# A change to a kernel

A Trainium2 kernel in Tile. Each change is traced through the code before it is run; then its result is given, and at the end why.

## The reference

~~~python
import numpy as np
import jax
import jax.numpy as jnp
def _softmax(x, axis=-1):
    return jax.nn.softmax(x, axis=axis)
def _gelu(x):
    return jax.nn.gelu(x, approximate=True)
def _silu(x):
    return jax.nn.silu(x)
def _sigmoid(x):
    return jax.nn.sigmoid(x)
def _layernorm(x, axis=-1, eps=1e-05):
    m = jnp.mean(x, axis=axis, keepdims=True)
    v = jnp.var(x, axis=axis, keepdims=True)
    return (x - m) / jnp.sqrt(v + eps)
def _scatter_add(tgt, idx, src, axis=0):
    return tgt.at[idx].add(src)
def _segment_sum(src, seg, n):
    return jax.ops.segment_sum(src, seg, n)
kernel_name = 'mk_xattn_seq_d1_seqx_r2_34e14f'
def setup_inputs(seed: int=0):
    np.random.seed(seed)
    _w = jnp.asarray
    def _rec_inputs():
        import jax
        import jax.numpy as jnp
        _rk = jax.random.key(seed)
        x = -0.0003929 + 0.9999 * jax.random.normal(jax.random.fold_in(_rk, 1), (8, 512, 1024), jnp.float32)
        _lenS = 512 - jax.random.randint(jax.random.fold_in(_rk, 7), (8,), 0, max(1, 512 // 4) + 1, jnp.int32)
        _lenS2 = 512 - jax.random.randint(jax.random.fold_in(_rk, 8), (8,), 0, max(1, 512 // 4) + 1, jnp.int32)
        _ctx_2048P = jax.random.normal(jax.random.fold_in(_rk, 11), (8, 16, 1024), jnp.float32)
        _ctx_2048c = jax.random.dirichlet(jax.random.fold_in(_rk, 511), 0.3 * jnp.ones((16,), jnp.float32), (8, 512))
        _ctx_2048t = jnp.einsum('bsk,bkd->bsd', _ctx_2048c, _ctx_2048P)
        _ctx_2048t = _ctx_2048t * jax.lax.rsqrt(jnp.mean(jnp.square(_ctx_2048t)) + 1e-12) * 0.953939
        ctx_2048 = -8.57375e-05 + 0.999917 * (_ctx_2048t + 0.3 * jax.random.normal(jax.random.fold_in(_rk, 611), (8, 512, 1024), jnp.float32))
        _validS = jnp.arange(512)[None, :] < _lenS[:, None]
        _validS2 = jnp.arange(512)[None, :] < _lenS2[:, None]
        _causal = jnp.tril(jnp.ones((512, 512), dtype=bool))
        mask_BxS2_bf1 = jnp.ones((8, 512), dtype=bool)
        return (x, ctx_2048, mask_BxS2_bf1)
    x, ctx_2048, mask_BxS2_bf1 = _rec_inputs()
    def _L0_xattn_setup():
        import jax, jax.numpy as jnp
        import numpy as np
        HIDDEN = 1024
        HEADS = 16
        HEAD_DIM = HIDDEN // HEADS
        LN_EPS = 1e-05
        GATE_INIT = 0.5
        def _layer_norm(x, gamma, beta):
            mu = jnp.mean(x, axis=-1, keepdims=True)
            var = jnp.mean(jnp.square(x - mu), axis=-1, keepdims=True)
            return (x - mu) * jax.lax.rsqrt(var + LN_EPS) * gamma + beta
        key = jax.random.key(seed)
        ks = jax.random.split(key, 8)
        B, T_TEXT, T_AUDIO = (4, 1024, 750)
        s = 0.02
        return {'hidden_states': jax.random.normal(ks[0], (B, T_TEXT, HIDDEN), jnp.float32), 'audio_kv': jax.random.normal(ks[1], (B, T_AUDIO, HIDDEN), jnp.float32), 'audio_attention_mask': jnp.ones((B, T_AUDIO), dtype=bool), 'Wq': jax.random.normal(ks[2], (HIDDEN, HIDDEN), jnp.float32) * s, 'Wk': jax.random.normal(ks[3], (HIDDEN, HIDDEN), jnp.float32) * s, 'Wv': jax.random.normal(ks[4], (HIDDEN, HIDDEN), jnp.float32) * s, 'Wo': jax.random.normal(ks[5], (HIDDEN, HIDDEN), jnp.float32) * s, 'ln_gamma': jnp.ones((HIDDEN,), jnp.float32), 'ln_beta': jnp.zeros((HIDDEN,), jnp.float32), 'gate': jnp.array([GATE_INIT], jnp.float32)}
    _L0_xattn_all = _L0_xattn_setup()
    _L0_xattn_in = {k: v for k, v in _L0_xattn_all.items() if k in ('Wq', 'Wk', 'Wv', 'Wo', 'ln_gamma', 'ln_beta', 'gate')}
    del _L0_xattn_all
    return {'x': x, 'ctx_2048': ctx_2048, 'mask_BxS2_bf1': mask_BxS2_bf1, 'L0_xattn_Wq': _L0_xattn_in['Wq'], 'L0_xattn_Wk': _L0_xattn_in['Wk'], 'L0_xattn_Wv': _L0_xattn_in['Wv'], 'L0_xattn_Wo': _L0_xattn_in['Wo'], 'L0_xattn_ln_gamma': _L0_xattn_in['ln_gamma'], 'L0_xattn_ln_beta': _L0_xattn_in['ln_beta'], 'L0_xattn_gate': _L0_xattn_in['gate']}
def reference(x, ctx_2048, mask_BxS2_bf1, L0_xattn_Wq, L0_xattn_Wk, L0_xattn_Wv, L0_xattn_Wo, L0_xattn_ln_gamma, L0_xattn_ln_beta, L0_xattn_gate):
    import jax
    import jax.numpy as jnp
    def _L0_xattn_ref(hidden_states, audio_kv, audio_attention_mask, Wq, Wk, Wv, Wo, ln_gamma, ln_beta, gate):
        import jax, jax.numpy as jnp
        import numpy as np
        HIDDEN = 1024
        HEADS = 16
        HEAD_DIM = HIDDEN // HEADS
        LN_EPS = 1e-05
        GATE_INIT = 0.5
        def _layer_norm(x, gamma, beta):
            mu = jnp.mean(x, axis=-1, keepdims=True)
            var = jnp.mean(jnp.square(x - mu), axis=-1, keepdims=True)
            return (x - mu) * jax.lax.rsqrt(var + LN_EPS) * gamma + beta
        B, Tt, D = hidden_states.shape
        Ta = audio_kv.shape[1]
        scale = HEAD_DIM ** (-0.5)
        a = _layer_norm(audio_kv, ln_gamma, ln_beta)
        Q = (hidden_states @ Wq.T).reshape(B, Tt, HEADS, HEAD_DIM).transpose(0, 2, 1, 3)
        K = (a @ Wk.T).reshape(B, Ta, HEADS, HEAD_DIM).transpose(0, 2, 1, 3)
        V = (a @ Wv.T).reshape(B, Ta, HEADS, HEAD_DIM).transpose(0, 2, 1, 3)
        scores = jnp.einsum('bhtd,bhsd->bhts', Q, K) * scale
        mask = audio_attention_mask[:, None, None, :]
        scores = jnp.where(mask, scores, jnp.float32(-jnp.inf))
        attn = jax.nn.softmax(scores, axis=-1)
        out = jnp.einsum('bhts,bhsd->bhtd', attn, V)
        out = out.transpose(0, 2, 1, 3).reshape(B, Tt, D)
        out = out @ Wo.T
        return hidden_states + jnp.tanh(gate) * out
    x = _L0_xattn_ref(x, ctx_2048, mask_BxS2_bf1, L0_xattn_Wq, L0_xattn_Wk, L0_xattn_Wv, L0_xattn_Wo, L0_xattn_ln_gamma, L0_xattn_ln_beta, L0_xattn_gate)
    return x
_drawn_inputs = setup_inputs
def setup_inputs(seed=0):
    import zlib
    import numpy as np
    out = dict(_drawn_inputs(seed))
    spreads = {'L0_xattn_ln_gamma': (1.0, 0.6), 'L0_xattn_ln_beta': (0.0, 0.428)}
    factors = {'L0_xattn_Wq': 4.139, 'L0_xattn_Wk': 4.16}
    for name, (base, spread) in spreads.items():
        noise = np.random.default_rng([zlib.crc32(name.encode()), seed]).standard_normal(out[name].shape)
        drawn = base * np.exp(spread * noise) if base else spread * noise
        out[name] = jnp.asarray(drawn.astype(out[name].dtype))
    for name, factor in factors.items():
        out[name] = (out[name] * factor).astype(out[name].dtype)
    return out
~~~

## The kernel

This version passes the check below.

~~~python
from contextlib import ExitStack
import concourse.bass as bass
import concourse.tile as tile
from concourse import mybir
from concourse.masks import make_identity
from concourse._compat import with_exitstack
FP = mybir.dt.float32
FR = mybir.dt.float32r
U8 = mybir.dt.uint8
AF = mybir.ActivationFunctionType
ALU = mybir.AluOpType
PSUM = bass.MemoryType.PSUM
B, T, S, D, H = 8, 512, 512, 1024, 16
NC = D // 128
NP = H // 2
BIG = 3.0e38
ADD, SUB = ALU.add, ALU.subtract
ASIDE = {1: (ADD, ((0, 0), (1, 1))), 2: (ADD, ((1, 0), (1, 1))), 3: (None, ((0, 0),)), 4: (None, ((1, 1),)),
         5: (ADD, ((0, 0), (0, 1))), 6: (SUB, ((1, 0), (0, 0))), 7: (SUB, ((0, 1), (1, 1)))}
BSIDE = {1: (ADD, ((0, 0), (1, 1))), 2: (None, ((0, 0),)), 3: (SUB, ((0, 1), (1, 1))), 4: (SUB, ((1, 0), (0, 0))),
         5: (None, ((1, 1),)), 6: (ADD, ((0, 0), (0, 1))), 7: (ADD, ((1, 0), (1, 1)))}
ORDER = (1, 2, 5, 3, 6, 4, 7)
EARLY, LATE = ORDER[:4], ORDER[4:]
SPLIT = ((0, 0), (0, 1), (1, 0))
@with_exitstack
def tile_cross_attention(
    ctx: ExitStack,
    tc: tile.TileContext,
    x: bass.AP,
    xT: bass.AP,
    c: bass.AP,
    mask: bass.AP,
    wq: bass.AP,
    wk: bass.AP,
    wv: bass.AP,
    wo: bass.AP,
    gamma: bass.AP,
    beta: bass.AP,
    gate: bass.AP,
    out: bass.AP,
):
    nc = tc.nc
    const = ctx.enter_context(tc.tile_pool(name="const", bufs=1))
    wpool = ctx.enter_context(tc.tile_pool(name="w", bufs=8))
    wraw = ctx.enter_context(tc.tile_pool(name="wraw", bufs=3))
    ident = const.tile([128, 128], FP)
    make_identity(nc, ident)
    gam = const.tile([128, NC], FP)
    bet = const.tile([128, NC], FP)
    nc.sync.dma_start(out=gam, in_=gamma)
    nc.sync.dma_start(out=bet, in_=beta)
    tg = const.tile([128, 1], FP)
    nc.sync.dma_start(out=tg, in_=gate.partition_broadcast(128))
    nc.scalar.activation(tg, tg, AF.Tanh)
    neghalf = const.tile([128, 1], FP)
    nc.vector.memset(neghalf, -0.5)
    ad = [tc.dram_tile([128, NC, S], FP, name=f"ad{b}") for b in range(B)]
    kd = [[tc.dram_tile([64, 2, 2, S], FR, name=f"kd{b}_{p}") for p in range(NP)] for b in range(B)]
    vd = [tc.dram_tile([128, NP, 4, 256], FR, name=f"vd{b}") for b in range(B)]
    od = [tc.dram_tile([128, NP, T], FP, name=f"od{b}") for b in range(B)]
    def split(hi, lo, src, scale=None):
        if scale is None:
            nc.scalar.copy(hi, src)
            nc.vector.tensor_tensor(lo, src, hi, SUB)
        else:
            nc.scalar.mul(hi, src, scale)
            nc.vector.scalar_tensor_tensor(lo, src, scale, hi, ALU.mult, SUB)
    def raw_block(src, kb, ob, n):
        raw = wraw.tile([128, 512], FP, name="wr", tag="wr")
        nc.sync.dma_start(out=raw, in_=src[kb * 4 + n, :, bass.ts(ob, 512)])
        return raw
    def load_weight(src, scale):
        w = wpool.tile([128, 2, D], FR, name="w", tag="w")
        for h in range(2):
            raw = wraw.tile([128, 512], FP, name="wr", tag="wr")
            nc.sync.dma_start(out=raw, in_=src[:, bass.ts(h, 512)])
            split(w[:, 0, bass.ts(h, 512)], w[:, 1, bass.ts(h, 512)], raw, scale)
        return w
    def weight_side(pool, block, sign, blocks, half, eng):
        w = pool.tile([128, 2, 2, 512], FR, name="w", tag="w")
        for n in range(2):
            r = [block(kb, ob, half * 2 + n) for kb, ob in blocks]
            if len(r) == 2:
                t = wraw.tile([128, 512], FP, name="ws", tag="ws", bufs=2)
                eng.tensor_tensor(t, r[0], r[1], sign)
                r = [t]
            split(w[:, 0, n, :], w[:, 1, n, :], r[0])
        return w
    def data_side(pool, tmp, raw, m, eng):
        sign, blocks = ASIDE[m]
        r = [raw[:, kb * 4:kb * 4 + 4, bass.ts(sb, 128)] for sb, kb in blocks]
        if len(r) == 2:
            t = tmp.tile([128, 4, 128], FP, name="sa", tag="sa")
            eng.tensor_tensor(t, r[0], r[1], sign)
            r = [t]
        a = pool.tile([128, 2, 4, 128], FR, name="sw", tag="sw")
        split(a[:, 0], a[:, 1], r[0])
        return a
    def take(m, ps, t, new, emit):
        if m in (1, 2, 5):
            t[m] = new(m)
            nc.scalar.copy(t[m], ps)
            if m != 1:
                nc.gpsimd.tensor_tensor(t[1], t[1], t[m], SUB)
            return
        n, row, col = {3: (5, 0, 1), 6: (5, 1, 1), 4: (2, 1, 0), 7: (2, 0, 0)}[m]
        nc.vector.tensor_tensor(t[n], ps, t[n], ADD)
        emit(row, col, t[n])
        if m in (3, 4):
            nc.gpsimd.tensor_tensor(t[n], t[n], t[1], ADD)
    def products(b, ws, pools, raws, emit, weight=None, between=None):
        swp, tmp, tpool, psum, ahead = pools
        items = [(m, q) for m in ORDER for q in range(2)]
        sides, t = {}, [{}, {}]
        def build(k):
            if k < len(items):
                m, q = items[k]
                sides[k] = data_side(swp, tmp, raws[q], m, nc.vector if m == 1 else nc.gpsimd)
            if k == len(items) - 1:
                raws.clear()
        for k in range(ahead):
            build(k)
        for k, (m, q) in enumerate(items):
            if weight and q == 0:
                weight(m)
            ps = psum.tile([128, 512], FP, name="bank", tag="bank")
            a = sides.pop(k)
            for n in range(4):
                w = ws[m][n // 2]
                for e, (l, h) in enumerate(SPLIT):
                    nc.tensor.matmul(ps, a[:, l, n, :], w[:, h, n % 2, :],
                                     start=n == 0 and e == 0, stop=n == 3 and e == 2)
            build(k + ahead)
            if between:
                between(k)
            take(m, ps, t[q], lambda i: tpool.tile([128, 512], FP, name=f"m{i}", tag=f"m{i}"),
                 lambda row, col, src: emit(b, q, row, col, src))
    wvs, wks, wqs, wos = {}, {}, [], {}
    with ExitStack() as es:
        wx = es.enter_context(tc.tile_pool(name="wx", bufs=6))
        def pool_of(m):
            return wpool if m in EARLY else wx
        with ExitStack() as es1:
            cp = es1.enter_context(tc.tile_pool(name="ctx", bufs=2))
            rp = es1.enter_context(tc.tile_pool(name="ar", bufs=2))
            tmp = es1.enter_context(tc.tile_pool(name="sa", bufs=2))
            tpool = es1.enter_context(tc.tile_pool(name="t", bufs=2))
            vst = es1.enter_context(tc.tile_pool(name="vst", bufs=2))
            sm = es1.enter_context(tc.tile_pool(name="smA", bufs=4))
            ptr = es1.enter_context(tc.tile_pool(name="ptr", bufs=2, space=PSUM))
            psum = es1.enter_context(tc.tile_pool(name="pv", bufs=6, space=PSUM))
            raws = {}
            def normalise(b, st):
                q, h = divmod(st, 2)
                ct = cp.tile([128, D], FP, name="ct", tag="ct")
                nc.sync.dma_start(out=ct, in_=c[b, bass.ts(st, 128), :])
                stats = sm.tile([128, 2, 6], FP, name="st")
                nc.vector.bn_stats(stats[:, 0, :], ct[:, 0:512])
                nc.vector.bn_stats(stats[:, 1, :], ct[:, 512:1024])
                mv = sm.tile([128, 2], FP, name="mv")
                nc.vector.bn_aggr(mv, stats)
                rs = sm.tile([128, 2], FP, name="rs")
                nc.vector.tensor_scalar(rs[:, 0:1], mv[:, 0:1], -1.0, None, ALU.mult)
                nc.vector.tensor_scalar(rs[:, 1:2], mv[:, 1:2], 1e-5, None, ALU.add)
                nc.gpsimd.tensor_tensor(rs[:, 1:2], rs[:, 1:2], neghalf, ALU.pow)
                (nc.vector if b == 0 else nc.gpsimd).tensor_scalar(ct, ct, rs[:, 0:1], rs[:, 1:2], ADD, ALU.mult)
                if h == 0:
                    raws.setdefault(b, {})[q] = rp.tile([128, NC, 256], FP, name="ar", tag="ar")
                raw = raws[b][q]
                for g in range(2):
                    tp = ptr.tile([128, 4, 128], FP, name="tp", tag="tp")
                    for j in range(4):
                        nc.tensor.transpose(tp[:, j, :], ct[:, bass.ts(g * 4 + j, 128)], ident)
                    for j in range(4):
                        dc = g * 4 + j
                        dst = raw[:, dc, bass.ts(h, 128)]
                        if j == 0:
                            nc.vector.tensor_scalar(dst, tp[:, j, :], gam[:, dc:dc + 1], bet[:, dc:dc + 1],
                                                    ALU.mult, ADD)
                        else:
                            nc.scalar.activation(dst, tp[:, j, :], AF.Identity,
                                                 bias=bet[:, dc:dc + 1], scale=gam[:, dc:dc + 1])
                if h == 1:
                    nc.sync.dma_start(out=ad[b][:, :, bass.ts(q, 256)], in_=raw)
            def store_v(b, q, row, col, src):
                vs = vst.tile([128, 4, 4, 64], FR, name="vs", tag="vs")
                src = src.rearrange("p (q r e) -> p q r e", r=2, e=64)
                split(vs[:, :, 0:4:3, :], vs[:, :, 1:3, :], src)
                nc.sync.dma_start(out=vd[b][:, bass.ts(col, 4), q * 2 + row, :].bitcast(FP),
                                  in_=vs.rearrange("p q a e -> p q (a e)").bitcast(FP))
            for st in range(4):
                normalise(0, st)
            with ExitStack() as es2:
                swp = es2.enter_context(tc.tile_pool(name="sw0", bufs=3))
                rw = es2.enter_context(tc.tile_pool(name="rw", bufs=4))
                kept = {}
                def kept_block(kb, ob, n):
                    if (kb, ob, n) not in kept:
                        tag = {(0, 0): "r11", (1, 1): "r22"}.get((kb, ob), "r12")
                        r = rw.tile([128, 512], FP, name=tag, tag=tag)
                        nc.sync.dma_start(out=r, in_=wv[kb * 4 + n, :, bass.ts(ob, 512)])
                        kept[kb, ob, n] = r
                    return kept[kb, ob, n]
                def first_weight(m):
                    wvs[m] = [weight_side(pool_of(m), kept_block, *BSIDE[m], h, nc.vector) for h in range(2)]
                products(0, wvs, (swp, tmp, tpool, psum, 2), raws[0], store_v, first_weight)
            with ExitStack() as es2:
                swp = es2.enter_context(tc.tile_pool(name="sw", bufs=9))
                for st in range(4):
                    normalise(1, st)
                def between(b, k):
                    if b + 1 < B and k in (7, 9, 11, 13):
                        normalise(b + 1, (k - 7) // 2)
                    if b == B - 1 and k % 2 == 1:
                        m = ORDER[k // 2]
                        sign, blocks = ASIDE[m]
                        wks[m] = [weight_side(pool_of(m), lambda kb, ob, n: raw_block(wk, kb, ob, n), sign,
                                              [(kb, ob) for ob, kb in blocks], h, nc.gpsimd) for h in range(2)]
                for b in range(1, B):
                    products(b, wvs, (swp, tmp, tpool, psum, 7), raws[b], store_v,
                             between=lambda k: between(b, k))
        with ExitStack() as es1:
            rp = es1.enter_context(tc.tile_pool(name="kr", bufs=4))
            swp = es1.enter_context(tc.tile_pool(name="sk", bufs=6))
            tmp = es1.enter_context(tc.tile_pool(name="sb", bufs=2))
            tpool = es1.enter_context(tc.tile_pool(name="tk", bufs=4))
            kst = es1.enter_context(tc.tile_pool(name="kst", bufs=2))
            psum = es1.enter_context(tc.tile_pool(name="pk", bufs=8, space=PSUM))
            items = [(pb, m, n) for pb in range(B // 2) for m in ORDER for n in range(4)]
            kept, sides, AHEAD = {}, {}, 5
            def kept_block(pb, kb, sb, n):
                key = (pb, kb, sb, n)
                if key not in kept:
                    tag = {(0, 0): "r11", (1, 1): "r22"}.get((kb, sb), "r12")
                    r = rp.tile([128, S], FP, name=tag, tag=tag)
                    nc.sync.dma_start(out=r, in_=ad[2 * pb + sb][:, kb * 4 + n, :])
                    kept[key] = r
                return kept[key]
            def build(k):
                if k >= len(items):
                    return
                pb, m, n = items[k]
                sign, blocks = BSIDE[m]
                r = [kept_block(pb, kb, sb, n) for kb, sb in blocks]
                if len(r) == 2:
                    t = tmp.tile([128, S], FP, name="sb", tag="sb")
                    (nc.vector if m == 1 else nc.gpsimd).tensor_tensor(t, r[0], r[1], sign)
                    r = [t]
                a = swp.tile([128, 2, S], FR, name="sk", tag="sk")
                split(a[:, 0], a[:, 1], r[0])
                sides[k] = a
            def store_k(pb, hp, row, col, src):
                ks = kst.tile([128, 2, S], FR, name="ks", tag="ks")
                split(ks[:, 0, :], ks[:, 1, :], src)
                for j in range(2):
                    nc.sync.dma_start(out=kd[2 * pb + col][row * 4 + hp][:, j, :, :].bitcast(FP),
                                      in_=ks[bass.ts(j, 64), :, :].bitcast(FP))
            for k in range(AHEAD):
                build(k)
            for k, (pb, m, n) in enumerate(items):
                if n == 0:
                    banks = [psum.tile([128, S], FP, name="bank", tag="bank") for _ in range(4)]
                    if m == ORDER[0]:
                        t = [{} for _ in range(4)]
                a, w = sides.pop(k), wks[m][n // 2]
                for hp in range(4):
                    for e, (h, l) in enumerate(SPLIT):
                        nc.tensor.matmul(banks[hp], w[:, h, n % 2, bass.ts(hp, 128)], a[:, l],
                                         start=n == 0 and e == 0, stop=n == 3 and e == 2)
                build(k + AHEAD)
                if n == 3:
                    for hp in range(4):
                        take(m, banks[hp], t[hp], lambda i: tpool.tile([128, S], FP, name=f"k{i}", tag=f"k{i}"),
                             lambda row, col, src: store_k(pb, hp, row, col, src))
                    if pb == B // 2 - 1 and m in EARLY:
                        for i in range(2):
                            wqs.append(load_weight(wq[len(wqs)], -0.125))
    def output_weight(pool, m, half):
        return weight_side(pool, lambda kb, ob, n: raw_block(wo, kb, ob, n), *BSIDE[m], half, nc.gpsimd)
    with ExitStack() as es:
        ring = es.enter_context(tc.tile_pool(name="xT", bufs=12))
        kp = es.enter_context(tc.tile_pool(name="k", bufs=2))
        vp = es.enter_context(tc.tile_pool(name="v", bufs=2))
        mp = es.enter_context(tc.tile_pool(name="mask", bufs=2))
        qp = es.enter_context(tc.tile_pool(name="q", bufs=2))
        sp = es.enter_context(tc.tile_pool(name="s", bufs=2))
        pp = es.enter_context(tc.tile_pool(name="p", bufs=10))
        ptp = es.enter_context(tc.tile_pool(name="pt", bufs=3))
        op = es.enter_context(tc.tile_pool(name="o", bufs=2))
        sm = es.enter_context(tc.tile_pool(name="smB", bufs=8))
        pq = es.enter_context(tc.tile_pool(name="pq", bufs=2, space=PSUM))
        psp = es.enter_context(tc.tile_pool(name="psp", bufs=2, space=PSUM))
        ptt = es.enter_context(tc.tile_pool(name="ptt", bufs=2, space=PSUM))
        ppv = es.enter_context(tc.tile_pool(name="ppv", bufs=2, space=PSUM))
        NPAIR = B * NP
        xts = [[] for _ in range(B)]
        mbs, qs, kts, vts, ots, p4s, pts, pos, qps = {}, {}, {}, {}, {}, {}, {}, {}, {}
        def load_x(b, dc):
            xr = wraw.tile([128, T], FP, name="wr", tag="wr")
            nc.sync.dma_start(out=xr, in_=xT[b, dc])
            t = ring.tile([128, 2, T], FR, name="xt", tag="xt")
            nc.scalar.copy(t[:, 0, :], xr)
            nc.gpsimd.tensor_tensor(t[:, 1, :], xr, t[:, 0, :], ALU.subtract)
            xts[b].append(t)
        def load_mask(b):
            mu = mp.tile([128, S], U8, name="mu", tag="mu")
            nc.sync.dma_start(out=mu, in_=mask[b].partition_broadcast(128))
            mb = mp.tile([128, S], FP, name="mb", tag="mb")
            nc.gpsimd.tensor_scalar(mb, mu, -BIG, BIG, ALU.mult, ALU.add)
            nc.gpsimd.tensor_scalar(mb, mb, 1.0e6, 0.0, ALU.mult, ALU.add)
            mbs[b] = mb
        def load_kv(i):
            b, hp = divmod(i, NP)
            kt = kp.tile([128, 2, 2, S], FR, name="kt", tag="kt")
            for j in range(2):
                nc.gpsimd.dma_start(out=kt[bass.ts(j, 64)], in_=kd[b][hp])
            vt = vp.tile([128, 4, 2, 128], FR, name="vt", tag="vt")
            nc.gpsimd.dma_start(out=vt.rearrange("p c h e -> p c (h e)"), in_=vd[b][:, hp, :, :])
            kts[i], vts[i] = kt, vt
        def q_part(i, dc):
            b, hp = divmod(i, NP)
            w = wqs[hp].rearrange("p l (c o) -> p l c o", o=128)
            if dc == 0:
                qps[i] = pq.tile([128, 512], FP, name="psq", tag="psq")
            for n, (l, m) in enumerate(((0, 0), (0, 1), (1, 0))):
                nc.tensor.matmul(qps[i], w[:, l, dc, :], xts[b][dc][:, m, :],
                                 start=(dc == 0 and n == 0), stop=(dc == NC - 1 and n == 2))
            if dc == NC - 1:
                ps = qps.pop(i)
                q = qp.tile([128, 2, T], FR, name="q", tag="q")
                for j in range(2):
                    a, z = bass.ts(j, 64), bass.ts(1 - j, 64)
                    nc.scalar.copy(q[a, j, :], ps[a])
                    nc.vector.tensor_tensor(q[z, j, :], ps[a], q[a, j, :], ALU.subtract)
                qs[i] = q
                if b == B - 1:
                    m, h = EARLY[hp // 2], hp % 2
                    wos.setdefault(m, []).append(output_weight(wpool, m, h))
        def scores(g, tt):
            i, j = divmod(g, 2)
            ps = psp.tile([128, S], FP, name="pss", tag="pss")
            for l in range(2):
                nc.tensor.matmul(ps, qs[i][:, j, bass.ts(tt, 128)], kts[i][:, j, l, :], start=(l == 0), stop=(l == 1))
            sc = sp.tile([128, S], FP, name="sc", tag="sc")
            mn = sm.tile([128, 1], FP, name="mn", tag="mn")
            nc.vector.tensor_tensor_reduce(sc, ps, mbs[i // NP], 1.0, BIG, ALU.add, ALU.min, mn)
            p = pp.tile([128, S], FP, name="p", tag="p")
            ssum = sm.tile([128, 1], FP, name="ssum", tag="ssum")
            nc.scalar.activation(p, sc, AF.Exp, bias=mn, scale=-1.0, accum_out=ssum)
            rinv = sm.tile([128, 1], FP, name="rinv", tag="rinv")
            nc.vector.reciprocal(rinv, ssum)
            nc.gpsimd.tensor_scalar(p, p, rinv, 0.0, ALU.mult, ALU.add)
            p4s.setdefault(g, []).append(p)
        def transposes(g, st):
            tp = ptt.tile([128, T], FP, name="tp", tag="tp")
            for tt in range(4):
                nc.tensor.transpose(tp[:, bass.ts(tt, 128)], p4s[g][tt][:, bass.ts(st, 128)], ident)
            pt = ptp.tile([128, 2, T], FR, name="pt", tag="pt")
            nc.scalar.copy(pt[:, 0, :], tp)
            nc.vector.tensor_tensor(pt[:, 1, :], tp, pt[:, 0, :], ALU.subtract)
            pts[g, st] = pt
        def values(g, st):
            i, j = divmod(g, 2)
            if st == 0:
                pos[g] = ppv.tile([128, T], FP, name="po", tag="po")
            po, pt = pos[g], pts.pop((g, st))
            for l in range(2):
                nc.tensor.matmul(po, vts[i][:, st, j, :], pt[:, l, :],
                                 start=(st == 0 and l == 0), stop=(st == 3 and l == 1))
            if st == 3:
                if j == 0:
                    ots[i] = op.tile([128, T], FP, name="ot", tag="ot")
                a, z = bass.ts(j, 64), bass.ts(1 - j, 64)
                ol = op.tile([128, T], FP, name="ol", tag="ol")
                nc.scalar.copy(ol[a], po[z])
                nc.vector.tensor_tensor(ots[i][a], po[a], ol[a], ALU.add)
                if j == 1:
                    nc.sync.dma_start(out=od[i // NP][:, i % NP, :], in_=ots[i])
        LT, LV, LQ = 5, 6, 2
        for dc in range(NC):
            load_x(0, dc)
        load_mask(0)
        load_kv(0)
        for dc in range(NC):
            q_part(0, dc)
        load_kv(1)
        for dc in range(LQ):
            q_part(1, dc)
        for k in range(8 * NPAIR + LV):
            i, r = divmod(k, 8)
            b, hp = divmod(i, NP)
            if i < NPAIR:
                if r == 0 and 1 <= i < NPAIR - 1:
                    load_kv(i + 1)
                if b + 1 < B:
                    if r == 4 and hp == 3:
                        load_mask(b + 1)
                    if r == 2 and 2 <= hp <= 5:
                        load_x(b + 1, hp - 2)
                    if hp == 6 and r in (0, 2, 4, 6):
                        load_x(b + 1, 4 + r // 2)
                scores(*divmod(k, 4))
            if 0 <= k - LT < 8 * NPAIR:
                transposes(*divmod(k - LT, 4))
            if 0 <= k - LV:
                values(*divmod(k - LV, 4))
            n, dc = divmod(k + LQ, 8)
            if n + 1 < NPAIR:
                q_part(n + 1, dc)
    with ExitStack() as es:
        wx = es.enter_context(tc.tile_pool(name="wy", bufs=6))
        rp = es.enter_context(tc.tile_pool(name="or", bufs=2))
        swp = es.enter_context(tc.tile_pool(name="so", bufs=9))
        tmp = es.enter_context(tc.tile_pool(name="sc", bufs=2))
        tpool = es.enter_context(tc.tile_pool(name="u", bufs=2))
        xp = es.enter_context(tc.tile_pool(name="xres", bufs=4))
        yp = es.enter_context(tc.tile_pool(name="y", bufs=3))
        psum = es.enter_context(tc.tile_pool(name="py", bufs=8, space=PSUM))
        raws = {}
        def load_o(b, q):
            raws.setdefault(b, {})[q] = rp.tile([128, NC, 256], FP, name="or", tag="or")
            nc.sync.dma_start(out=raws[b][q], in_=od[b][:, :, bass.ts(q, 256)])
        def store_y(b, q, row, col, src):
            at = (b, bass.ts(q * 2 + row, 128), bass.ts(col, 512))
            xr = xp.tile([128, 512], FP, name="xres", tag="xres")
            nc.sync.dma_start(out=xr, in_=x[at])
            y = yp.tile([128, 512], FP, name="y", tag="y")
            nc.vector.scalar_tensor_tensor(y, src, tg, xr, ALU.mult, ADD)
            nc.sync.dma_start(out=out[at], in_=y)
        def late_weight(m):
            if m in LATE:
                wos[m] = [output_weight(wx, m, h) for h in range(2)]
        def between(b, k):
            if b + 1 < B and k in (7, 9):
                load_o(b + 1, (k - 7) // 2)
        for q in range(2):
            load_o(0, q)
        for b in range(B):
            products(b, wos, (swp, tmp, tpool, psum, 7), raws[b], store_y,
                     late_weight if b == 0 else None, lambda k: between(b, k))
def kernel(**inputs):
    import numpy as np
    import concourse.bacc as bacc
    from concourse.bass_utils import run_bass_kernel_spmd
    g = {k: np.asarray(v) for k, v in inputs.items()}
    x = np.ascontiguousarray(g["x"])
    def by_head(w):
        return w.T.reshape(NC, 128, NP, 128).transpose(2, 1, 0, 3).reshape(NP, 128, D)
    def by_chunk(w):
        return w.T.reshape(NC, 128, D)
    ins = {
        "x": x,
        "xT": x.transpose(0, 2, 1).reshape(B, NC, 128, T),
        "ctx": g["ctx_2048"],
        "mask": np.ascontiguousarray(g["mask_BxS2_bf1"]).view(np.uint8),
        "wq": by_head(g["L0_xattn_Wq"]),
        "wk": by_chunk(g["L0_xattn_Wk"]),
        "wv": by_chunk(g["L0_xattn_Wv"]),
        "wo": by_chunk(g["L0_xattn_Wo"]),
        "gamma": g["L0_xattn_ln_gamma"].reshape(NC, 128).T,
        "beta": g["L0_xattn_ln_beta"].reshape(NC, 128).T,
        "gate": g["L0_xattn_gate"],
    }
    nc = bacc.Bacc("TRN2", target_bir_lowering=False, num_devices=1)
    arrays, args = {}, []
    for name, a in ins.items():
        a = np.ascontiguousarray(a)
        arrays[f"in_{name}_dram"] = a
        args.append(nc.dram_tensor(f"in_{name}_dram", a.shape, mybir.dt.from_np(a.dtype), kind="ExternalInput").ap())
    args.append(nc.dram_tensor("out_0_dram", (B, T, D), FP, kind="ExternalOutput").ap())
    with tile.TileContext(nc) as tc:
        tile_cross_attention(tc, *args)
    r = run_bass_kernel_spmd(nc, [arrays], core_ids=[0])
    return r.results[0]["out_0_dram"]
~~~

## The check

Each version is built for the chip and then run in the instruction-level simulator with its race detector on. The run must end, and the outputs must be finite and agree with the reference within bounds. A version can fail by a data race, a semaphore race, a deadlock, NaN or inf, wrong values, a read of memory that it has not written, or a refusal by the build. The simulator fills memory that was never written with NaN and refuses most reads of bytes that still belong to an earlier tile. Tile gives a tile its slot at its first write; tiles of one tag take their slots in the order in which the code first writes them, while other ready work may be reordered; a deadlock over slots is found when the kernel is built.

## Change 1, to the kernel above

~~~diff
--- before.py
+++ after.py
@@ -55,7 +55,7 @@
     neghalf = const.tile([128, 1], FP)
     nc.vector.memset(neghalf, -0.5)
     ad = [tc.dram_tile([128, NC, S], FP, name=f"ad{b}") for b in range(B)]
-    kd = [[tc.dram_tile([64, 2, 2, S], FR, name=f"kd{b}_{p}") for p in range(NP)] for b in range(B)]
+    kd = [[tc.dram_tile([128, 2, S], FR, name=f"kd{b}_{p}") for p in range(NP)] for b in range(B)]
     vd = [tc.dram_tile([128, NP, 4, 256], FR, name=f"vd{b}") for b in range(B)]
     od = [tc.dram_tile([128, NP, T], FP, name=f"od{b}") for b in range(B)]
     def split(hi, lo, src, scale=None):
@@ -76,13 +76,13 @@
             nc.sync.dma_start(out=raw, in_=src[:, bass.ts(h, 512)])
             split(w[:, 0, bass.ts(h, 512)], w[:, 1, bass.ts(h, 512)], raw, scale)
         return w
-    def weight_side(pool, block, sign, blocks, half, eng):
+    def weight_side(pool, block, sign, blocks, half, eng, keep=None):
         w = pool.tile([128, 2, 2, 512], FR, name="w", tag="w")
         for n in range(2):
             r = [block(kb, ob, half * 2 + n) for kb, ob in blocks]
             if len(r) == 2:
-                t = wraw.tile([128, 512], FP, name="ws", tag="ws", bufs=2)
-                eng.tensor_tensor(t, r[0], r[1], sign)
+                t = r[0] if keep is None else wraw.tile([128, 512], FP, name="wr", tag="wr")
+                eng[n].tensor_tensor(t, r[0], r[1], sign)
                 r = [t]
             split(w[:, 0, n, :], w[:, 1, n, :], r[0])
         return w
@@ -141,8 +141,9 @@
         def pool_of(m):
             return wpool if m in EARLY else wx
         with ExitStack() as es1:
-            cp = es1.enter_context(tc.tile_pool(name="ctx", bufs=2))
-            rp = es1.enter_context(tc.tile_pool(name="ar", bufs=2))
+            cp = es1.enter_context(tc.tile_pool(name="ctx", bufs=3))
+            rp = es1.enter_context(tc.tile_pool(name="ar", bufs=3))
+            swp = es1.enter_context(tc.tile_pool(name="sw", bufs=7))
             tmp = es1.enter_context(tc.tile_pool(name="sa", bufs=2))
             tpool = es1.enter_context(tc.tile_pool(name="t", bufs=2))
             vst = es1.enter_context(tc.tile_pool(name="vst", bufs=2))
@@ -163,7 +164,7 @@
                 nc.vector.tensor_scalar(rs[:, 0:1], mv[:, 0:1], -1.0, None, ALU.mult)
                 nc.vector.tensor_scalar(rs[:, 1:2], mv[:, 1:2], 1e-5, None, ALU.add)
                 nc.gpsimd.tensor_tensor(rs[:, 1:2], rs[:, 1:2], neghalf, ALU.pow)
-                (nc.vector if b == 0 else nc.gpsimd).tensor_scalar(ct, ct, rs[:, 0:1], rs[:, 1:2], ADD, ALU.mult)
+                (nc.vector if b == 0 and h == 0 else nc.gpsimd).tensor_scalar(ct, ct, rs[:, 0:1], rs[:, 1:2], ADD, ALU.mult)
                 if h == 0:
                     raws.setdefault(b, {})[q] = rp.tile([128, NC, 256], FP, name="ar", tag="ar")
                 raw = raws[b][q]
@@ -188,46 +189,44 @@
                 split(vs[:, :, 0:4:3, :], vs[:, :, 1:3, :], src)
                 nc.sync.dma_start(out=vd[b][:, bass.ts(col, 4), q * 2 + row, :].bitcast(FP),
                                   in_=vs.rearrange("p q a e -> p q (a e)").bitcast(FP))
+            kept = {}
+            def first_block(kb, ob, n):
+                if (kb, ob) not in ((0, 0), (1, 1), (0, 1)):
+                    return raw_block(wv, kb, ob, n)
+                if (kb, ob) not in kept:
+                    kept[kb, ob] = wx.tile([128, 4, 512], FP, name="w", tag="w")
+                    for i in range(4):
+                        nc.sync.dma_start(out=kept[kb, ob][:, i, :], in_=wv[kb * 4 + i, :, bass.ts(ob, 512)])
+                return kept[kb, ob][:, n, :]
+            def first_weight(m):
+                def block(kb, ob, n):
+                    if m == 7 or (m == 4 and n >= 2):
+                        return raw_block(wv, kb, ob, n)
+                    return first_block(kb, ob, n)
+                wvs[m] = [weight_side(pool_of(m), block, *BSIDE[m], h, (nc.vector, nc.gpsimd), True) for h in range(2)]
+            def between(b, k):
+                if b + 1 < B and k in (1, 3, 9, 11):
+                    normalise(b + 1, {1: 0, 3: 1, 9: 2, 11: 3}[k])
+                if b == B - 1 and k % 2 == 1:
+                    m = ORDER[k // 2]
+                    sign, blocks = ASIDE[m]
+                    wks[m] = [weight_side(pool_of(m), lambda kb, ob, n: raw_block(wk, kb, ob, n), sign,
+                                          [(kb, ob) for ob, kb in blocks], h, (nc.gpsimd, nc.vector))
+                              for h in range(2)]
             for st in range(4):
                 normalise(0, st)
-            with ExitStack() as es2:
-                swp = es2.enter_context(tc.tile_pool(name="sw0", bufs=3))
-                rw = es2.enter_context(tc.tile_pool(name="rw", bufs=4))
-                kept = {}
-                def kept_block(kb, ob, n):
-                    if (kb, ob, n) not in kept:
-                        tag = {(0, 0): "r11", (1, 1): "r22"}.get((kb, ob), "r12")
-                        r = rw.tile([128, 512], FP, name=tag, tag=tag)
-                        nc.sync.dma_start(out=r, in_=wv[kb * 4 + n, :, bass.ts(ob, 512)])
-                        kept[kb, ob, n] = r
-                    return kept[kb, ob, n]
-                def first_weight(m):
-                    wvs[m] = [weight_side(pool_of(m), kept_block, *BSIDE[m], h, nc.vector) for h in range(2)]
-                products(0, wvs, (swp, tmp, tpool, psum, 2), raws[0], store_v, first_weight)
-            with ExitStack() as es2:
-                swp = es2.enter_context(tc.tile_pool(name="sw", bufs=9))
-                for st in range(4):
-                    normalise(1, st)
-                def between(b, k):
-                    if b + 1 < B and k in (7, 9, 11, 13):
-                        normalise(b + 1, (k - 7) // 2)
-                    if b == B - 1 and k % 2 == 1:
-                        m = ORDER[k // 2]
-                        sign, blocks = ASIDE[m]
-                        wks[m] = [weight_side(pool_of(m), lambda kb, ob, n: raw_block(wk, kb, ob, n), sign,
-                                              [(kb, ob) for ob, kb in blocks], h, nc.gpsimd) for h in range(2)]
-                for b in range(1, B):
-                    products(b, wvs, (swp, tmp, tpool, psum, 7), raws[b], store_v,
-                             between=lambda k: between(b, k))
+            for b in range(B):
+                products(b, wvs, (swp, tmp, tpool, psum, 5), raws[b], store_v,
+                         first_weight if b == 0 else None, lambda k: between(b, k))
         with ExitStack() as es1:
             rp = es1.enter_context(tc.tile_pool(name="kr", bufs=4))
-            swp = es1.enter_context(tc.tile_pool(name="sk", bufs=6))
-            tmp = es1.enter_context(tc.tile_pool(name="sb", bufs=2))
+            swp = es1.enter_context(tc.tile_pool(name="sk", bufs=5))
+            tmp = es1.enter_context(tc.tile_pool(name="sb", bufs=1))
             tpool = es1.enter_context(tc.tile_pool(name="tk", bufs=4))
-            kst = es1.enter_context(tc.tile_pool(name="kst", bufs=2))
+            kst = es1.enter_context(tc.tile_pool(name="kst", bufs=4))
             psum = es1.enter_context(tc.tile_pool(name="pk", bufs=8, space=PSUM))
             items = [(pb, m, n) for pb in range(B // 2) for m in ORDER for n in range(4)]
-            kept, sides, AHEAD = {}, {}, 5
+            kept, sides, AHEAD = {}, {}, 4
             def kept_block(pb, kb, sb, n):
                 key = (pb, kb, sb, n)
                 if key not in kept:
@@ -243,7 +242,7 @@
                 sign, blocks = BSIDE[m]
                 r = [kept_block(pb, kb, sb, n) for kb, sb in blocks]
                 if len(r) == 2:
-                    t = tmp.tile([128, S], FP, name="sb", tag="sb")
+                    t = r[0] if m in (6, 4, 7) else tmp.tile([128, S], FP, name="sb", tag="sb")
                     (nc.vector if m == 1 else nc.gpsimd).tensor_tensor(t, r[0], r[1], sign)
                     r = [t]
                 a = swp.tile([128, 2, S], FR, name="sk", tag="sk")
@@ -252,9 +251,7 @@
             def store_k(pb, hp, row, col, src):
                 ks = kst.tile([128, 2, S], FR, name="ks", tag="ks")
                 split(ks[:, 0, :], ks[:, 1, :], src)
-                for j in range(2):
-                    nc.sync.dma_start(out=kd[2 * pb + col][row * 4 + hp][:, j, :, :].bitcast(FP),
-                                      in_=ks[bass.ts(j, 64), :, :].bitcast(FP))
+                nc.sync.dma_start(out=kd[2 * pb + col][row * 4 + hp].bitcast(FP), in_=ks.bitcast(FP))
             for k in range(AHEAD):
                 build(k)
             for k, (pb, m, n) in enumerate(items):
@@ -276,7 +273,7 @@
                         for i in range(2):
                             wqs.append(load_weight(wq[len(wqs)], -0.125))
     def output_weight(pool, m, half):
-        return weight_side(pool, lambda kb, ob, n: raw_block(wo, kb, ob, n), *BSIDE[m], half, nc.gpsimd)
+        return weight_side(pool, lambda kb, ob, n: raw_block(wo, kb, ob, n), *BSIDE[m], half, (nc.gpsimd, nc.vector))
     with ExitStack() as es:
         ring = es.enter_context(tc.tile_pool(name="xT", bufs=12))
         kp = es.enter_context(tc.tile_pool(name="k", bufs=2))
@@ -313,7 +310,7 @@
             b, hp = divmod(i, NP)
             kt = kp.tile([128, 2, 2, S], FR, name="kt", tag="kt")
             for j in range(2):
-                nc.gpsimd.dma_start(out=kt[bass.ts(j, 64)], in_=kd[b][hp])
+                nc.gpsimd.dma_start(out=kt[bass.ts(j, 64)], in_=kd[b][hp].rearrange("(j d) l s -> d j l s", d=64))
             vt = vp.tile([128, 4, 2, 128], FR, name="vt", tag="vt")
             nc.gpsimd.dma_start(out=vt.rearrange("p c h e -> p c (h e)"), in_=vd[b][:, hp, :, :])
             kts[i], vts[i] = kt, vt
@@ -409,8 +406,8 @@
                 q_part(n + 1, dc)
     with ExitStack() as es:
         wx = es.enter_context(tc.tile_pool(name="wy", bufs=6))
-        rp = es.enter_context(tc.tile_pool(name="or", bufs=2))
-        swp = es.enter_context(tc.tile_pool(name="so", bufs=9))
+        rp = es.enter_context(tc.tile_pool(name="or", bufs=3))
+        swp = es.enter_context(tc.tile_pool(name="so", bufs=8))
         tmp = es.enter_context(tc.tile_pool(name="sc", bufs=2))
         tpool = es.enter_context(tc.tile_pool(name="u", bufs=2))
         xp = es.enter_context(tc.tile_pool(name="xres", bufs=4))
@@ -431,12 +428,12 @@
             if m in LATE:
                 wos[m] = [output_weight(wx, m, h) for h in range(2)]
         def between(b, k):
-            if b + 1 < B and k in (7, 9):
-                load_o(b + 1, (k - 7) // 2)
+            if b + 1 < B and k in (1, 9):
+                load_o(b + 1, k // 9)
         for q in range(2):
             load_o(0, q)
         for b in range(B):
-            products(b, wos, (swp, tmp, tpool, psum, 7), raws[b], store_y,
+            products(b, wos, (swp, tmp, tpool, psum, 6), raws[b], store_y,
                      late_weight if b == 0 else None, lambda k: between(b, k))
 def kernel(**inputs):
     import numpy as np
~~~

### Trace

1. Inventory, in diff order.
- `kd` tiles go from [64,2,2,S] to [128,2,S].
- `weight_side`: `eng` is now a pair indexed by `n`, and tag "ws" goes. The sum lands in `r[0]` or, with `keep`, in a fresh "wr" tile.
- V-phase pools: "ctx" and "ar" go to 3 bufs; one "sw" pool of 7 replaces sw0/rw/sw.
- `normalise`: the `ct` scaling moves to gpsimd for batch 0 odd tiles.
- `first_block`/`first_weight`: three whole wv blocks are kept in pool `wx`, tag "w"; `between` normalises at k = 1, 3, 9, 11; lookahead is 5.
- K phase: sk 5, sb 1, kst 4, AHEAD 4; for m in (6, 4, 7) the sum is written into `r[0]`.
- `store_k` uses one DMA; `load_kv` rearranges `kd`.
- Final phase: "or" 3, "so" 8, lookahead 6, loads at k = 1 and 9.

2. `kd`. The old write put partition `j*64+d` of `ks` at `kd[d, j]`. The new one copies `ks` whole, and the read `"(j d) l s -> d j l s", d=64` gives row `j*64+d` at `[d, j]`. Both sides of the read are [64,2,2,512], and the partition step is on the DRAM side only. The SBUF side `kt[bass.ts(j, 64)]` keeps its partitions in dim 0. The same bytes arrive.

3. `weight_side` without `keep`: does `t = r[0]` damage a tile read later? The callers without `keep` are the wk lambda and `output_weight`. Both use `raw_block`, which makes a new "wr" tile on each call, so nothing reads it later except `split`. All three callers pass a pair for `eng`. Two raws per step fit in three slots.

4. `weight_side` with `keep`. For m=1 both blocks are kept and `t` is one "wr" tile. For m=4 half 1 and all of m=7 both blocks are raw, so r0, r1 and t take exactly 3 "wr" slots. The next r0 waits for the add, the next r1 likewise, and the next t waits for `split`. Each of those waits is met by earlier instructions, so no cycle forms.

5. `wx` slots (6, of 8192 B; kept is 4*512*4 = 8192 and a weight 2*2*512*4 = 8192). First writes in order: kept(0,0) and kept(1,1) at m=1, kept(0,1) at m=3, then w for m=6 halves 0 and 1, then m=4 half 0. That makes six. The seventh is m=4 half 1.
   Does anything live on hold a slot? kept(1,1) is last read at m=3 since `m == 7` goes raw. kept(0,1) is last read at m=6. kept(0,0) is last read at m=4 half 0, because `m == 4 and n >= 2` goes raw. Three slots come free for m=4 half 1 and the two m=7 halves, and every releasing read is traced before them.

6. V-phase space, in bytes. const 512 + 4*32 = 640; w 65536; wraw 6144; wx 49152; ctx 12288; ar 24576; sw 28672; sa 4096; t 12288; vst 8192; smA 512. The total is 212096. The Trainium skill's SBUF page gives about 208 KiB usable, 212992. The old second half sums to 212096 as well (ws 4096 more, ctx 4096 and ar 8192 less, sw 36864 in place of 28672). It fits.

7. "ar" with 3 slots. At batch b, k=1, `raws[b+1][0]` takes the third slot beside the two of batch b. `raws[b+1][1]` is first written at k=9. Lookahead 5 puts `build(12)` at k=7 and `build(13)`, with `raws.clear()`, at k=8, so both old tiles have had their last reads traced by then. For "sw", items k to k+5 are 6 of 7 slots. `products(b + 1)` finds both q present, since st 2 and 3 ran at k=9 and 11.

8. K-phase counts. "sk": items k to k+4 are 5 of 5, and slot k frees after matmuls already traced. "sb" with 1 slot serves only m=1 and m=3 and frees at each `split`. kst and tk are staging tiles with ordered release. kr 24 + sk 20 + sb 2 + tk 24 + kst 16 = 86 KiB, on top of 118 KiB plus 640 B, is about 204.6 KiB.

9. K phase, the in-place sum. The line is `t = r[0] if m in (6, 4, 7) else tmp.tile(...)`, where `r[0]` comes from `kept_block(pb, kb, sb, n)`. That function returns the stored tile again for the same key. Is each `r[0]` at its last use?
   - m=6: `BSIDE[6]` is `(ADD, ((0, 1), (0, 0)))`. `r[0]` is (0,1), whose users are m=3 and m=6. ORDER is 1, 2, 5, 3, 6, 4, 7, so this is its last use. Sound.
   - m=4: `(SUB, ((1, 0), (0, 0)))`. `r[0]` is (1,0), first loaded here. After the sum the tile holds B21 - B11.
   - m=7: `(ADD, ((1, 0), (1, 1)))`. `r[0]` is again key (pb,1,0,n).

10. By hand for pb=0, n=0. The m=4 build finds (0,1,0,0) missing from `kept`, loads `ad[0][:, 4, :]` into an "r12" slot, and writes `tensor_tensor(t, r[0], r[1], SUB)` over it. Four items later the m=7 build tests `if key not in kept`; the key is present, so no DMA follows and the tile with B21 - B11 is returned. Adding (1,1) gives B21 - B11 + B22 in place of B21 + B22. The same holds for n = 1, 2, 3 and for pb = 1, 2, 3, as nothing removes keys. Tile tracks the write and the later read, so they are ordered: there is no race, and the result is the same on every schedule.

11. Where it goes. `take` maps 7 to `(2, 0, 0)`: `t[2]` plus the bank is emitted as row 0, col 0. M7 lacks nothing but gains -(A12 - A22)·B11, a term of the size of K itself. `store_k` then writes wrong K for the heads of row 0 (pairs 0 to 3) of batch `2*pb + 0`, that is, batches 0, 2, 4 and 6. `t[2]` has no later reader, so the other quadrants stay right. The scores of half the heads in half the batches are then against wrong keys. Softmax of them selects other values, and the `mn` subtraction keeps everything finite. The wv path escapes this, because its m=4 and m=7 use raw copies and a fresh `t`.

12. Final phase. "or" with 3: `load_o(b+1, 0)` at k=1 takes the third slot. k=9 gives `9 // 9` = 1, after `build(13)` at k=7. "so" has 7 live of 8. The total is about 204.6 KiB. No fault.

13. Weighing. Slots, space and dependencies close for every hunk, so the build and the run should end. One fault is certain on every schedule: the K-phase tile (1,0) is overwritten at m=4 and reread at m=7. The forecast is finite but wrong outputs in the even batches, far outside rounding, since Wq and Wk are scaled up to sharpen the attention.

Verdict before the run: it gives wrong values (chance of passing: 3 in 100).

### Result

The version gave wrong values.

~~~text
output 0 (8, 512, 1024): relative error 1.345e-01 (under 2e-2 is asked for); farthest at (2, 393, 893): 0.4538835883140564 for 1.5215272903442383
~~~

## Why change 1 failed

Another version passed the same check. Against the failing version:

~~~diff
--- before.py
+++ after.py
@@ -242,7 +242,7 @@
                 sign, blocks = BSIDE[m]
                 r = [kept_block(pb, kb, sb, n) for kb, sb in blocks]
                 if len(r) == 2:
-                    t = r[0] if m in (6, 4, 7) else tmp.tile([128, S], FP, name="sb", tag="sb")
+                    t = r[1] if m in (6, 4) else r[0] if m == 7 else tmp.tile([128, S], FP, name="sb", tag="sb")
                     (nc.vector if m == 1 else nc.gpsimd).tensor_tensor(t, r[0], r[1], sign)
                     r = [t]
                 a = swp.tile([128, 2, S], FR, name="sk", tag="sk")
~~~

The code decides: `kept_block` returns the same tile for a repeated key and never reloads it, so an in-place sum may only overwrite a block at its last use.

`ORDER` ends 6, 4, 7. `BSIDE[6]` is `(ADD, ((0, 0), (0, 1)))`, `BSIDE[4]` is `(SUB, ((1, 0), (0, 0)))` and `BSIDE[7]` is `(ADD, ((1, 0), (1, 1)))`. `t = r[0] if m in (6, 4, 7)` therefore goes wrong twice:
- m=6 turns (0,0) into B11+B12, and m=4 reads it.
- m=4 then leaves B21-B11-B12 in (1,0), and m=7 reads that in place of B21.

`take` emits m=4 as row 1, column 0, now off by -A22·B12. It emits m=7 as row 0, column 0, which inherits that error and adds -(A12-A22)·(B11+B12). `store_k` puts column 0 into batch `2 * pb + col`, so K is wrong for every head of the even batches. The farthest element, in batch 2, agrees. The values stay finite.

The repair writes `r[1]` for 6 and 4 and `r[0]` for 7: (0,1), (0,0) and (1,0), each at its last reader. That cures the fault. The kernel before the change was protected by a fresh "sb" tile for each sum.

A chip would be harmed too: the overwrite is in the program's dataflow and happens on any schedule.

The trace in hindsight. The outcome was right, but only one of two overwrites was found. Steps 9 and 10 decided it with m=4 and m=7.

Step 9 is false: "`BSIDE[6]` is `(ADD, ((0, 1), (0, 0)))`". The code prints `((0, 0), (0, 1))`, so `r[0]` is (0,0), which m=4 reads later; "Sound" falls with it. Its "After the sum the tile holds B21 - B11" is false too, as is step 10's "the tile with B21 - B11 is returned": the tile holds B21-B11-B12.

Step 10 is false at "B21 - B11 + B22": m=7 gets B21-B11-B12+B22.

Step 11 is false at "-(A12 - A22)·B11" and "the other quadrants stay right": row 1, column 0 is off by -A22·B12. Its "half the heads" is all 16. Its "its m=4 and m=7 use raw copies" is also too broad: in the wv path m=4 half 0 reads the kept (0,0), and the fresh `t` is what protects it.

Step 13's "One fault" is two; the passing version has neither.

The result does not separately measure the space and slot counts, though the passing version keeps those lines.

To carry over. When a change writes a result over a cached operand, list every later reader of that key in the actual processing order, copying the operand order of each table entry from the code, and accept the overwrite only at the key's last reader.
